# A change to a kernel

A Trainium2 kernel in raw Bass for eight cores. Each change is traced through the code before it is run; then its result is given, and at the end why.

## The inputs

From the reference program:

~~~python
kernel_name = 'mk_seq_postln_d1_jaxref_1024_0634b2'
def setup_inputs(seed: int = 0):
    np.random.seed(seed)
    _w = jnp.asarray
    def _L0_attn_setup():
        import jax, jax.numpy as jnp
        import numpy as np
        B, S, E, H, D = (2, 2048, 1024, 16, 64)
        key = jax.random.key(seed)
        ks = jax.random.split(key, 9)
        sc = 0.02
        return {'x': jax.random.normal(ks[0], (B, S, E), dtype=jnp.float32), 'Wq': jax.random.normal(ks[1], (H, E, D), dtype=jnp.float32) * sc, 'bq': jax.random.normal(ks[2], (H, D), dtype=jnp.float32) * sc, 'Wk': jax.random.normal(ks[3], (H, E, D), dtype=jnp.float32) * sc, 'bk': jax.random.normal(ks[4], (H, D), dtype=jnp.float32) * sc, 'Wv': jax.random.normal(ks[5], (H, E, D), dtype=jnp.float32) * sc, 'bv': jax.random.normal(ks[6], (H, D), dtype=jnp.float32) * sc, 'Wo': jax.random.normal(ks[7], (E, E), dtype=jnp.float32) * sc, 'bo': jax.random.normal(ks[8], (E,), dtype=jnp.float32) * sc}
    _L0_attn_in = _L0_attn_setup()
    def _L0_ffn_setup():
        import jax, jax.numpy as jnp
        import numpy as np
        DIM = 1024
        HIDDEN = 3072
        SCALE = 1.0 / 127.0
        def _dequant(w_int, dtype):
            return w_int.astype(dtype) * jnp.asarray(SCALE, dtype)
        key = jax.random.key(seed)
        k_x, k_g, k_u, k_d = jax.random.split(key, 4)
        x = jax.random.normal(k_x, (4, 2048, DIM), dtype=jnp.float32)
        w_gate = jax.random.randint(k_g, (HIDDEN, DIM), -127, 128, dtype=jnp.int32)
        w_up = jax.random.randint(k_u, (HIDDEN, DIM), -127, 128, dtype=jnp.int32)
        w_down = jax.random.randint(k_d, (DIM, HIDDEN), -127, 128, dtype=jnp.int32)
        return {'x': x, 'w_gate': w_gate, 'w_up': w_up, 'w_down': w_down}
    _L0_ffn_in = _L0_ffn_setup()
    _d = {
        "L0_attn_x": _L0_attn_in["x"],
        "L0_attn_Wq": _L0_attn_in["Wq"],
        "L0_attn_bq": _L0_attn_in["bq"],
        "L0_attn_Wk": _L0_attn_in["Wk"],
        "L0_attn_bk": _L0_attn_in["bk"],
        "L0_attn_Wv": _L0_attn_in["Wv"],
        "L0_attn_bv": _L0_attn_in["bv"],
        "L0_attn_Wo": _L0_attn_in["Wo"],
        "L0_attn_bo": _L0_attn_in["bo"],
        "L0_ffn_w_gate": _L0_ffn_in["w_gate"],
        "L0_ffn_w_up": _L0_ffn_in["w_up"],
        "L0_ffn_w_down": _L0_ffn_in["w_down"],
    }
    _x0 = _d["L0_attn_x"]
    _d["L0_attn_x"] = jax.random.normal(jax.random.fold_in(jax.random.key(seed), 1), (4, 4096, 1024), dtype=_x0.dtype)
    del _x0
    return _d
~~~

## The kernel

This version passes the check below. Parts that the changes do not touch are left out, as marked.

~~~python
import itertools
import numpy as np
import ml_dtypes
from contextlib import ExitStack
import concourse.bass as bass
import concourse.mybir as mybir
from concourse.bass_utils import run_bass_kernel_spmd
F32 = mybir.dt.float32
BF16 = mybir.dt.bfloat16
I32 = mybir.dt.int32
AF = mybir.ActivationFunctionType
ALU = mybir.AluOpType
SEQ, EMB, NHEAD, DHEAD, HID = 4096, 1024, 16, 64, 3072
NPAIR, NEC, NHC = 8, 8, 24
NTC = SEQ // 128
NQ = 2176
SCALE = 0.125
FS2 = 1.0 / (127.0 * 127.0)
EPS = 1e-5
NSLOT = 11
STEP = 2
LAG = 16
PROJECTED = 7
NROWS = 7
SBUF0 = 16512
KB = 1024
# ... lines 27 to 42 left out
        self.nset = sum(sets)
        self.parts = parts
        self.ny2 = ny2
    def key(self, q):
        for a, b in self.rows:
            if q < b - a:
                return a + q
            q -= b - a
ROLES = (Role(((768, 2944),), (9, 8), (384, 512), 3),
         Role(((0, 768), (2944, 4096)), (8, 7), (512, 448), 4))
class Plan:
    SCORES, PRODUCTS, CHANGE, EXP, MASK, EVICT, DIVIDE = 1, 0.28, 0.5, 4.7, 1.5, 5, 6
    def __init__(self, role):
        self.role = role
        self.quarters = []
        self.block_end = []
# ... lines 59 to 63 left out
                self.block_end.append(len(self.quarters) - 1)
        n = len(self.quarters)
        self.tiles = [range(h, min(h + 4, n)) for h in range(0, n, 4)]
        self.steps = -(-len(self.tiles) // STEP)
        self.masked = {}
        self.for_scores = {}
        self.for_products = {}
        self.need = {}
        for h, (p, b, kc, qt) in enumerate(self.quarters):
# ... lines 73 to 83 left out
        self.units = []
# ... lines 85 to 87 left out
        self.before = []
# ... lines 89 to 105 left out
        first = self._first_units()
# ... lines 107 to 111 left out
    def size(self, u):
        if u[0] == 'K':
            return self.role.xblocks[u[2]][1] // 64
        if u[0] == 'Q':
            return self.q_rows(u)[1] // 64
        if u[0] == 'V':
            return 4 * len(self.v_chunks(u))
        return dict(W=8, Y=24, T=2)[u[0]]
    def q_rows(self, u):
        return self.role.blocks[u[2]][:2] if u[1] == 0 else self.role.spans[u[2]]
    def v_chunks(self, u):
        return range(2 * u[2], min(2 * u[2] + 2, self.role.chunks))
    def diagonal(self, h):
        _, b, kc, qt = self.quarters[h]
        return kc == self.role.blocks[b][2] + qt
# ... lines 127 to 139 left out
    def _attention(self):
        n, nb = len(self.tiles), len(self.role.blocks)
# ... lines 142 to 149 left out
        for g in range(self.steps):
# ... lines 151 to 168 left out
            while queue or ready and (clock < begin + STEP * self.EXP or len(ready) > LAG):
# ... lines 170 to 181 left out
                elif may_u and not (may_p and border):
                    u, first, last = queue.pop(0)
                    if first == 0:
                        self._new(*u)
                        done = self.quarters[ready[0]] if ready else self.quarters[4 * STEP * g]
                        assert u[0] != 'V' or done[0] >= 2 * u[1] - 2, u
                        assert u[0] != 'W' or ('O', nb * 7 + u[1] // 2) in self.pe, u
                    no = self.unit_no[u]
                    self.pe.append(('U', (no, first, last)))
                    clock += last - first
# ... lines 192 to 206 left out
        done = {what for what in self.dve if what[0] == 'N'}
        self.late = [qt for g in sorted(norms) for qt in norms[g] if ('N', qt) not in done]
    def _first(self, h):
        return self.quarters[h][2:] == (0, 0)
    def _products(self, h):
        self.pe.append(('P', h))
        if h not in self.block_end:
            return None
        block = self.block_end.index(h)
        if block:
            self.pe.append(('O', block - 1))
        return block
    def _shares(self):
        out = {}
        nb = len(self.role.blocks)
        def last_step(p):
            return self.block_end[nb * p + nb - 1] // (4 * STEP)
        units = []
        for u, need in self.need.items():
            if u in self.unit_no:
                continue
            kind, a, i = u
            first = 0
            if kind in 'KQ' and a >= 2:
                first = last_step(a - 2)
            elif kind == 'V' and a >= 2:
                first = last_step(2 * a - 3) + 5
            units.append((first, need, u))
        begin = last_step(NPAIR - 2) + PROJECTED
        units = [(first, min(need, begin), u) for first, need, u in units]
        self._spread(out, sorted(units, key=lambda x: x[1]), range(begin))
        rows = []
        for qt in range(NROWS):
            first = self.block_end[nb * (NPAIR - 1) + qt // 2 + 1] // (4 * STEP) + 5
            rows += [(first, self.steps, ('W', qt, 0)), (first, self.steps, ('W', qt, 1))]
            if qt:
                rows.append((first, self.steps, ('T', qt - 1)))
        self._spread(out, rows, range(begin, self.steps))
        return out
    def _spread(self, out, units, steps):
        units = list(units)
        flow = [self.size(u) for _, _, u in units]
        left = 0
        needs = [need for _, need, _ in units]
        now, done = None, 0
        for g in steps:
            here = out[g] = []
            total, rate = 0, 0.0
            for need, size in zip(needs, flow):
                total += size
                rate = max(rate, total / max(need - g, 1))
            left += rate
            for k, size in enumerate(flow):
                part = min(size, rate)
                flow[k] -= part
                rate -= part
            while now or units:
                must = (now or units[0])[1] <= g + 1
                if not now:
                    may = [x for x in units if x[0] <= g]
                    if not may or left < 2 and not must:
                        break
                    now = may[0]
                    units.remove(now)
                size = self.size(now[2])
                share = size - done if must or left >= size - done - 2.5 or size < 8 else 4
                here.append((now[2], done, done + share))
                done += share
                left -= share
                if done < size:
                    break
                assert g < now[1], (g, now)
                now, done = None, 0
                if left < 8 and not (units and units[0][1] <= g + 1):
                    break
        assert not units and not now
    def _waves(self, *ws):
        for w in ws:
            self.pe.append(('G', w))
            self.act.append(('G', w))
            self.dve.append(('H', w))
    def _network(self):
        role, nb = self.role, len(self.block_end)
        ring = itertools.cycle((0, 2, 1))
        def unit(*u):
            self._unit(*u, bank=next(ring))
        unit('W', NROWS, 0)
        for h in self.late_p:
            block = self._products(h)
            if block is not None:
                self.dve.append(('D', block))
        for qt in self.late:
            if ('R', qt) not in self.act:
                self.act.append(('R', qt))
            self.dve.append(('N', qt))
        w = 0
        for qt in range(NROWS, role.nset):
            if qt > NROWS:
                unit('T', qt - 2)
                unit('W', qt, 0)
                self.dve.append(('N', qt - 1))
            unit('W', qt, 1)
            if qt == NROWS + 1:
                self.pe.append(('O', nb - 1))
                self.dve.append(('B', nb - 1))
            self._waves(w)
            self.act.append(('R', qt))
            w += 1
        unit('T', role.nset - 2)
        self.dve.append(('N', role.nset - 1))
        self._waves(w)
        unit('T', role.nset - 1)
        w += 1
        q0 = 0
        for half in range(2):
            self._waves(*range(w, self.pass_end[half] + 1))
            w = self.pass_end[half] + 1
            for qt in range(q0, q0 + role.sets[half]):
                unit('Y', qt, 0)
                if qt > q0:
                    self.dve.append(('N', role.nset + qt - 1))
                unit('Y', qt, 1)
                self.act.append(('R', role.nset + qt))
            self.dve.append(('N', role.nset + qt))
            q0 += role.sets[half]
    def _new(self, *unit, bank=0):
        no = self.unit_no[unit] = len(self.units)
        if unit[:2] not in {u[:2] for u in self.units}:
            self.first_of.add(unit)
        self.units.append(unit)
        self.bank.append(bank)
        self.before.append(self.last_in[bank])
        self.last_in[bank] = no
        return no
    def _unit(self, *unit, bank=0):
        u = self._new(*unit, bank=bank)
        self.pe.append(('U', (u, 0, self.size(unit))))
        self.dve.append(('E', u))
    def done(self, *unit):
        return self.unit_no[unit] + 1
    def all_done(self, kind, a):
        return max(no for no, u in enumerate(self.units) if u[:2] == (kind, a)) + 1
def build():
    nc = bass.Bass("TRN2", target_bir_lowering=False)
    es = ExitStack()
    d = {}
    for name, shape, dt in [
        ('x', (8, 128, NEC, 512), F32), ('xq', (NQ, EMB), F32),
        ('wq', (NPAIR, 128, NEC, 128), F32), ('wk', (NPAIR, 128, NEC, 128), F32),
        ('wv', (4, 128, NEC, 256), F32), ('wo', (128, NPAIR, EMB), F32),
        ('bq', (128, NPAIR), F32), ('bk', (128, NPAIR), F32),
        ('bo', (128, EMB), F32), ('bv', (128, NPAIR), F32),
        ('wg', (NHC, 128, NEC, 128), I32), ('wu', (NHC, 128, NEC, 128), I32),
        ('wd', (128, NHC, EMB), I32),
        ('mk', (128, 128), BF16), ('ident', (128, 128), BF16), ('role', (1, 1), I32),
    ]:
        d[name] = nc.dram_tensor(name, list(shape), dt, kind="ExternalInput").ap()
    y = nc.dram_tensor('y', [NQ, EMB], F32, kind="ExternalOutput").ap()
    es.enter_context(nc.sbuf_tensor('arena', [128, 207 * KB], mybir.dt.uint8))
    ps_s = [es.enter_context(nc.psum_tensor(f'ps_s{i}', [128, 2, 512], F32)) for i in range(3)]
    ps_u = es.enter_context(nc.psum_tensor('ps_u', [128, 512], F32))
    bank_o = es.enter_context(nc.psum_tensor('bank_o', [128, 512], F32))
    ps_o = bank_o[:, 0:260].rearrange("p (q h f) -> p q h f", q=2, h=2)
    ps_t = bank_o[:, 260:388].bitcast(BF16)
    unit_banks = [ps_u[:], ps_s[2][:, 0, :], ps_s[2][:, 1, :]]
    def sem(name):
        return es.enter_context(nc.semaphore(name))
    sem_const = sem('sem_const')
# ... lines 375 to 383 left out
    sem_bo = [sem(f'sem_bo{i}') for i in range(12)]
    sem_xq = [sem(f'sem_xq{i}') for i in range(12)]
    sem_unit = sem('sem_unit')
    sem_ev = sem('sem_ev')
    sem_s = sem('sem_s')
    sem_exp = sem('sem_exp')
    sem_mask = sem('sem_mask')
    sem_pv = sem('sem_pv')
    sem_block = sem('sem_block')
    sem_rec = sem('sem_rec')
    sem_o = sem('sem_o')
    sem_tr = sem('sem_tr')
    sem_ot = sem('sem_ot')
    sem_bn = sem('sem_bn')
    sem_mv = sem('sem_mv')
    sem_ln = sem('sem_ln')
# ... lines 400 to 406 left out
    def place(name, kb, shape, dt):
        return nc.alloc_sbuf_tensor_at(name, list(shape), dt, offset=SBUF0 + int(kb * KB))
    wgb = place('wgb', 80, [128, 4, NEC, 128], BF16)
    wub = place('wub', 88, [128, 4, NEC, 128], BF16)
    V2 = place('V2', 96, [128, 2, NTC, 4, 65], BF16)
# ... lines 412 to 416 left out
    xq_sb = [place(f'xq_sb{i}', kb, [128, EMB], F32)
             for i, kb in enumerate((160.5, 164.5, 191.5, 195.5, 199.5, 64, 68, 72, 76, 52, 56, 60))]
    PT = place('PT', 168.5, [128, NSLOT, 2, 512], BF16)
    o_nat = place('o_nat', 190.5, [128, 2, 2, 128], BF16)
    gs = place('gs', 203.5, [128, 2, 512], BF16)
    ident = place('ident_sb', 206, [128, 128], BF16)
    mask_sb = place('mask_sb', 206.25, [128, 128], BF16)
    rec = place('rec', 206.5, [128, 2, 2, 2], F32)
    bv_sb = place('bv_sb', 206.65625, [128, NPAIR], F32)
    bq_sb = place('bq_sb', 206.6875, [128, NPAIR], F32)
    bk_sb = place('bk_sb', 206.71875, [128, NPAIR], F32)
    eps_sb = place('eps_sb', 206.75, [128, 1], F32)
    st = place('st', 206.78125, [128, 2, 2, 6], F32)
    mv = place('mv', 206.875, [128, 2, 2], F32)
    ln_sb = place('ln_sb', 206.90625, [128, 2, 1], F32)
    rs = place('rs', 206.9375, [128, 2, 1], F32)
    consts = [('bq', bq_sb), ('bk', bk_sb), ('bv', bv_sb), ('mk', mask_sb), ('ident', ident)]
    def programs(r):
        role = ROLES[r]
        plan = Plan(role)
        nq, ny2, nblock = role.n, role.ny2, len(role.blocks)
        ntile = len(plan.tiles)
        rows_pass = 128 * max(role.sets)
        def place(name, kb, shape, dt):
            return nc.alloc_sbuf_tensor_at(f'{name}_{r}', list(shape), dt, offset=SBUF0 + int(kb * KB))
        o_allT = place('o_allT', 0, [128, NPAIR, nq], BF16)
# ... lines 443 to 451 left out
        def xT(ec, k, n):
            return x01[:, ec, k:k + n] if k + n <= 1024 else x2[:, ec, k - 1024:k + n - 1024]
        def hslot(hc):
            return (hc + 8) % NHC
        def pass_row(q):
            return q if q < 128 * role.sets[0] else q - 128 * role.sets[0]
        def xq_slot(qt):
            return qt if qt < 12 else qt - 8
        def block_rows(b):
            return b // nblock, *role.blocks[b % nblock][:2]
        def sync_program(sp):
            for qt in range(role.nset):
                if qt < 2:
                    sp.wait_ge(sem_unit, plan.all_done('V', 3))
                elif qt == 5:
                    sp.wait_ge(sem_unit, plan.all_done('K', 7))
                    sp.wait_ge(sem_unit, plan.all_done('Q', 7))
                elif qt >= 12:
                    sp.wait_ge(sem_ev, plan.done('W', xq_slot(qt), 1))
                sp.dma_start(xq_sb[xq_slot(qt)][:], d['bo']).then_inc(sem_bo[xq_slot(qt)], 16)
            for j in range(role.nset):
                sp.wait_ge(sem_n, role.nset + j + 1)
                sp.dma_start(y[j * 128:(j + 1) * 128], y2[:, j % ny2]).then_inc(sem_y[j % ny2], 16)
            for i in range(ny2):
                sp.wait_ge(sem_y[i], 16 * len(range(i, role.nset, ny2)))
        def gpsimd_program(pool):
            def load_qk(p):
                if p >= 2:
                    pool.wait_ge(sem_unit, plan.all_done('K', p - 2))
                    pool.wait_ge(sem_unit, plan.all_done('Q', p - 2))
                pool.dma_start(wk_sb[:, p % 2], d['wk'][p]).then_inc(sem_wk[p % 2], 16)
                pool.dma_start(wq_sb[:, p % 2], d['wq'][p]).then_inc(sem_wq[p % 2], 16)
            def load_v(g):
                if g >= 2:
                    pool.wait_ge(sem_unit, plan.all_done('V', g - 2))
                pool.dma_start(wv_sb[:, g % 2], d['wv'][g]).then_inc(sem_wv[g % 2], 16)
            def load_x(b):
                k, n = role.xblocks[b]
                pool.dma_start(x2[:, :, k - 1024:k + n - 1024], d['x'][b][:, :, 0:n]).then_inc(sem_xin[b], 16)
            def add_rows(qt):
                slot = xq_slot(qt)
                pool.wait_ge(sem_bo[slot], 16 * (qt // 12 + 1))
                pool.dma_start(xq_sb[slot][:], d['xq'][qt * 128:(qt + 1) * 128],
                               accum_op=ALU.add).then_inc(sem_xq[slot], 16)
            def load_gu(i):
                if i >= 4:
                    pool.wait_ge(sem_u, max(w for w, x in enumerate(plan.waves) if x[0] == i - 4) + 1)
                hc = i % NHC
                pool.dma_start(wgb[:, i % 4], d['wg'][hc]).then_inc(sem_wgu[i % 4], 16)
                pool.dma_start(wub[:, i % 4], d['wu'][hc]).then_inc(sem_wgu[i % 4], 16)
# ... lines 502 to 506 left out
            for a in range(2):
                pool.memset(V2[:, a, :, :, 64:65], 1.0).then_inc(sem_preset, 1)
            for b in range(3, len(role.xblocks)):
                load_x(b)
# ... lines 511 to 516 left out
            load_v(3)
            for p in range(4, NPAIR):
                load_qk(p)
            pool.wait_ge(sem_pv, plan.block_end[nblock * 6 - 1] // 4 + 1)
            pool.dma_start(wo_sb[:], d['wo']).then_inc(sem_wo, 16)
            for qt in range(5):
                add_rows(qt)
            pool.wait_ge(sem_unit, plan.all_done('K', 7))
            pool.wait_ge(sem_unit, plan.all_done('Q', 7))
            for i in range(4):
                load_gu(i)
            for qt in range(5, role.nset):
                add_rows(qt)
            def load_wd(c):
                pool.dma_start(wd_sb[:, 4 * c:4 * c + 4], d['wd'][:, 4 * c:4 * c + 4]).then_inc(sem_wd, 16)
            pool.wait_ge(sem_pv, ntile)
            for c in range(3):
                load_wd(c)
            pool.wait_ge(sem_tr, NPAIR * nblock)
            load_gu(4)
            for c in range(3, 6):
                load_wd(c)
                load_gu(2 + c)
            for i in range(8, 2 * NHC):
                load_gu(i)
        def tensor_program(pe):
            seen_exp = seen_ev = seen_o = seen_ot = 0
            def project(unit, ps, first, last):
                kind, a, i = unit
                size = plan.size(unit)
# ... lines 547 to 580 left out
            def rows_out(unit, ps, first, last):
                nonlocal seen_ot
                _, qt, half = unit
                if unit == ('W', 0, 0):
                    pe.wait_ge(sem_wo, 16)
                if nblock * 7 + qt // 2 + 1 > seen_ot:
                    seen_ot = nblock * 7 + qt // 2 + 1
                    pe.wait_ge(sem_ot, seen_ot)
                for hdc in range(first, last):
                    inst = pe.matmul(ps, o_allT[:, hdc, qt * 128:(qt + 1) * 128],
                                     wo_sb[:, hdc, half * 512:(half + 1) * 512],
                                     start=(hdc == 0), stop=(hdc == NPAIR - 1))
                return inst
            def block_out(b):
                nonlocal seen_o
                if b == 0:
                    pe.wait_ge(sem_const, 16 * len(consts))
                if b + 1 > seen_o:
                    seen_o = b + 1
                    pe.wait_ge(sem_o, b + 1)
                for i in range(block_rows(b)[2] // 128):
                    inst = pe.transpose(ps_t[:, i * 128:(i + 1) * 128], o_nat[:, b % 2, i, :], ident[:])
                inst.then_inc(sem_tr, 1)
            def transposed(qt, ps):
                pe.wait_ge(sem_n, qt + 1)
                out = ps.bitcast(BF16).rearrange("p (e k) -> p e k", k=128)
                for ec in range(NEC):
                    inst = pe.transpose(out[:, ec, :], x1[:, qt, ec * 128:(ec + 1) * 128], ident[:])
                return inst
            def down(unit, ps):
                _, qt, half = unit
                if qt == 0 and half == 0:
                    pe.wait_ge(sem_wd, 16 * 6)
                if half == 0:
                    last = max(w for w, (i, q, n) in enumerate(plan.waves)
                               if q <= 128 * qt + 127 < q + n and i % NHC == NHC - 1)
                    pe.wait_ge(sem_h, last + 1)
                q = pass_row(128 * qt)
                for hc in range(NHC):
# ... lines 620 to 623 left out
            def scores(m):
                nonlocal seen_exp, seen_ev
                if m - 2 > seen_exp:
                    seen_exp = m - 2
                    pe.wait_ge(sem_exp, m - 2)
                if m == 2 and plan.nfirst > seen_ev:
                    seen_ev = plan.nfirst
                    pe.wait_ge(sem_ev, plan.nfirst)
                h = plan.tiles[m][0]
                while h <= plan.tiles[m][-1]:
                    p, b, kc, qt = plan.quarters[h]
                    n = 2 if h < plan.tiles[m][-1] and plan.quarters[h + 1][:3] == (p, b, kc) else 1
                    for k in range(n):
                        for u in plan.for_scores.get(h + k, ()):
                            if plan.done(*u) > seen_ev:
                                seen_ev = plan.done(*u)
                                pe.wait_ge(sem_ev, plan.done(*u))
                    c, q = 128 * (h % 4), role.blocks[b][0] + 128 * qt
                    for i in range(2):
                        rows = slice(64 * i, 64 * i + 64)
                        inst = pe.matmul(ps_s[m % 3][:, i, c:c + 128 * n],
                                         K2T[rows, p % 2, kc * 128:(kc + 1) * 128],
                                         Q2T[rows, p % 2, q:q + 128 * n],
                                         start=True, stop=True, tile_position=(64 * i, 0))
                    h += n
                inst.then_inc(sem_s, 1)
            def products(h):
                nonlocal seen_exp, seen_ev, seen_o
                p, b, kc, qt = plan.quarters[h]
                m = h // 4
                if h == 0:
                    pe.wait_ge(sem_preset, 3)
                if kc == 0 and qt == 0 and nblock * p + b > seen_o:
                    seen_o = nblock * p + b
                    pe.wait_ge(sem_o, nblock * p + b)
                for u in plan.for_products.get(h, ()):
                    if plan.done(*u) > seen_ev:
                        seen_ev = plan.done(*u)
                        pe.wait_ge(sem_ev, plan.done(*u))
                if plan.diagonal(h):
                    if not any(plan.diagonal(k) for k in range(4 * m, h)):
                        seen_exp = max(seen_exp, m + 1)
                        pe.wait_ge(sem_mask, plan.masked[m] + 1)
                elif m + 1 > seen_exp:
                    seen_exp = m + 1
                    pe.wait_ge(sem_exp, m + 1)
                c = 128 * (h % 4)
                for k in range(2):
                    inst = pe.matmul(ps_o[:, qt, k, :], PT[:, m % NSLOT, k, c:c + 128],
                                     V2[:, (p // 2) % 2, kc, 2 * (p % 2) + k, :],
                                     start=(kc == 0 and qt == 0 and k == 0),
                                     stop=plan.diagonal(h), skip_group_check=True)
                if h == plan.block_end[0]:
                    inst.then_inc(sem_block, 1)
                if h == plan.tiles[m][-1]:
                    inst.then_inc(sem_pv, 1)
            def wave(w):
                nonlocal seen_ev
                i, q, n = plan.waves[w]
                hc = i % NHC
                if w == 0:
                    pe.wait_ge(sem_exp, ntile)
                if w == min(k for k, x in enumerate(plan.waves) if x[0] == i):
                    pe.wait_ge(sem_wgu[i % 4], 32 * (i // 4 + 1))
                if hc == 0 and plan.done('T', (q + n - 1) // 128) > seen_ev:
                    seen_ev = plan.done('T', (q + n - 1) // 128)
                    pe.wait_ge(sem_ev, seen_ev)
                if w >= 2:
                    pe.wait_ge(sem_silu, w - 1)
                for ec in range(NEC):
                    inst = pe.matmul(ps_s[w % 2][:, 0, 0:n], wgb[:, i % 4, ec, :], x1T[:, ec, q:q + n],
                                     start=(ec == 0), stop=(ec == NEC - 1))
                inst.then_inc(sem_g, 1)
                if w >= 2:
                    pe.wait_ge(sem_h, w - 1)
                for ec in range(NEC):
                    inst = pe.matmul(ps_s[w % 2][:, 1, 0:n], wub[:, i % 4, ec, :], x1T[:, ec, q:q + n],
                                     start=(ec == 0), stop=(ec == NEC - 1))
                inst.then_inc(sem_u, 1)
            for what, no in plan.pe:
                if what == 'U':
                    no, first, last = no
                    unit, ps = plan.units[no], unit_banks[plan.bank[no]]
                    if first == 0 and plan.before[no] is not None and plan.before[no] + 1 > seen_ev:
                        seen_ev = plan.before[no] + 1
                        pe.wait_ge(sem_ev, seen_ev)
                    if first == 0 and plan.bank[no] and no >= plan.nfirst:
                        pe.wait_ge(sem_exp, ntile)
                    if unit[0] == 'W':
                        inst = rows_out(unit, ps, first, last)
# ... lines 714 to 719 left out
                    if last == plan.size(unit):
                        inst.then_inc(sem_unit, 1)
                elif what == 'S':
                    scores(no)
                elif what == 'P':
                    products(no)
                elif what == 'O':
                    block_out(no)
                else:
                    wave(no)
        def scalar_program(act):
            act.wait_ge(sem_preset, 3)
            for what, no in plan.act:
                if what == 'X':
                    act.wait_ge(sem_s, no + 1)
                    if no >= NSLOT:
                        act.wait_ge(sem_pv, no - NSLOT + 1)
                    act.activation(PT[:, no % NSLOT], ps_s[no % 3][:], AF.Exp,
                                   scale=SCALE).then_inc(sem_exp, 1)
                elif what == 'R':
                    act.wait_ge(sem_mv, no + 1)
                    act.activation(ln_sb[:, no % 2], mv[:, no % 2, 1:2], AF.Ln,
                                   bias=eps_sb[:]).then_inc(sem_ln, 1)
                    act.wait_ge(sem_ln, no + 1)
                    act.activation(rs[:, no % 2], ln_sb[:, no % 2], AF.Exp,
                                   scale=-0.5).then_inc(sem_rs, 1)
                else:
                    act.wait_ge(sem_g, no + 1)
                    if no >= 2:
                        act.wait_ge(sem_h, no - 1)
                    n = plan.waves[no][2]
                    act.activation(gs[:, no % 2, 0:n], ps_s[no % 2][:, 0, 0:n], AF.Silu,
                                   scale=1.0 / 127.0).then_inc(sem_silu, 1)
        def vector_program(dve):
            def project(unit, ps):
                kind, a, i = unit
                if kind == 'K':
                    k, n = role.xblocks[i]
                    dve.tensor_scalar(K2T[:, a % 2, k:k + n], ps[:, 0:n],
                                      bk_sb[:, a:a + 1], None, ALU.add).then_inc(sem_ev, 1)
                elif kind == 'Q':
                    q, n = plan.q_rows(unit)
                    dve.tensor_scalar(Q2T[:, a % 2, q:q + n], ps[:, 0:n],
                                      bq_sb[:, a:a + 1], None, ALU.add).then_inc(sem_ev, 1)
                else:
                    c = plan.v_chunks(unit)
                    dve.tensor_copy(V2[:, a % 2, c[0]:c[-1] + 1, :, 0:64],
                                    ps[:, 0:256 * len(c)].rearrange("p (c h f) -> p c h f", h=4, f=64)
                                    ).then_inc(sem_ev, 1)
            def rows_in(b):
                dve.wait_ge(sem_tr, b + 1)
                p, q, n = block_rows(b)
                dve.tensor_scalar(o_allT[:, p, q:q + n], ps_t[:, 0:n], bv_sb[:, p:p + 1], None,
                                  ALU.add).then_inc(sem_ot, 1)
            def normalised(b):
                if b:
                    dve.wait_ge(sem_tr, b)
                else:
                    dve.wait_ge(sem_block, 1)
                n = block_rows(b)[2] // 128
                dve.reciprocal(rec[:, b % 2, 0:n], ps_o[:, 0:n, :, 64]).then_inc(sem_rec, 1)
                if b:
                    rows_in(b - 1)
                dve.wait_ge(sem_rec, b + 1)
                dve.tensor_mul(o_nat[:, b % 2, 0:n].rearrange("p q (h f) -> p q h f", f=64),
                               ps_o[:, 0:n, :, 0:64],
                               rec[:, b % 2, 0:n].unsqueeze(3).broadcast_to([128, n, 2, 64])).then_inc(sem_o, 1)
            def statistics(row, half, norm):
                dve.bn_stats(st[:, norm % 2, half, :], row).then_inc(sem_bn, 1)
                if half == 1:
                    dve.wait_ge(sem_bn, 2 * norm + 2)
                    dve.bn_aggr(mv[:, norm % 2, :], st[:, norm % 2]).then_inc(sem_mv, 1)
            def rows_out(unit, ps, no):
                _, qt, half = unit
                cols = slice(half * 512, (half + 1) * 512)
                if half == 0:
                    dve.wait_ge(sem_xq[xq_slot(qt)], 16 * (qt // 12 + 1))
                    if qt >= 2:
                        dve.wait_ge(sem_n, qt - 1)
                dve.tensor_add(y1[:, qt % 2, cols], ps, xq_sb[xq_slot(qt)][:, cols]).then_inc(sem_ev, 1)
                dve.wait_ge(sem_ev, no + 1)
                statistics(y1[:, qt % 2, cols], half, qt)
            def down(unit, ps, no):
                _, qt, half = unit
                cols = slice(half * 512, (half + 1) * 512)
                if half == 0 and qt >= ny2:
                    dve.wait_ge(sem_y[qt % ny2], 16 * (qt // ny2))
                dve.scalar_tensor_tensor(y2[:, qt % ny2, cols], ps, FS2, x1[:, qt, cols],
                                         ALU.mult, ALU.add).then_inc(sem_ev, 1)
                dve.wait_ge(sem_ev, no + 1)
                statistics(y2[:, qt % ny2, cols], half, role.nset + qt)
            dve.wait_ge(sem_const, 16 * len(consts))
            for what, no in plan.dve:
                if what == 'E':
                    unit, ps = plan.units[no], unit_banks[plan.bank[no]]
                    dve.wait_ge(sem_unit, no + 1)
                    if unit[0] == 'W':
                        rows_out(unit, ps, no)
                    elif unit[0] == 'T':
                        qt = unit[1]
                        dve.tensor_copy(x1T[:, :, qt * 128:(qt + 1) * 128],
                                        ps.bitcast(BF16).rearrange("p (e k) -> p e k", k=128)
                                        ).then_inc(sem_ev, 1)
                    elif unit[0] == 'Y':
                        down(unit, ps, no)
                    else:
                        project(unit, ps)
                elif what == 'M':
                    dve.wait_ge(sem_exp, no + 1)
                    for h in plan.tiles[no]:
                        if plan.diagonal(h):
                            c = 128 * (h % 4)
                            part = PT[:, no % NSLOT, :, c:c + 128]
                            inst = dve.tensor_mul(part, part, mask_sb[:].unsqueeze(1).broadcast_to([128, 2, 128]))
                    inst.then_inc(sem_mask, 1)
                elif what == 'D':
                    normalised(no)
                elif what == 'B':
                    rows_in(no)
                elif what == 'N':
                    dve.wait_ge(sem_rs, no + 1)
                    if no < role.nset:
# ... lines 842 to 846 left out
                else:
# ... lines 848 to 850 left out
                    if no == plan.pass_end[0] + 1:
                        dve.wait_ge(sem_unit, plan.done('Y', role.sets[0] - 1, 1))
                    q = pass_row(q)
                    dve.tensor_mul(hT[:, hslot(i % NHC), q:q + n], ps_s[no % 2][:, 1, 0:n],
# ... lines 855 to 857 left out
    with nc.Block() as block:
        @block.sync
        def _(sp):
            for name, dst in consts:
                sp.dma_start(dst[:], d[name]).then_inc(sem_const, 16)
            role = sp.alloc_register('role_sp')
            sp.reg_load(role, d['role'][0:1, 0:1])
            with sp.If_eq(role, 0):
                roles[0][0](sp)
            with sp.Else():
                roles[1][0](sp)
        @block.gpsimd
        def _(pool):
            role = pool.alloc_register('role_pool')
            pool.reg_load(role, d['role'][0:1, 0:1])
            pool.dma_start(wk_sb[:, 0], d['wk'][0]).then_inc(sem_wk[0], 16)
            for i in range(4):
                ecs = slice(2 * i, 2 * i + 2)
                pool.dma_start(x01[:, ecs, 0:512], d['x'][0][:, ecs, :]).then_inc(sem_x0[i], 16)
            pool.dma_start(wv_sb[:, 0], d['wv'][0]).then_inc(sem_wv[0], 16)
            pool.dma_start(wq_sb[:, 0], d['wq'][0]).then_inc(sem_wq[0], 16)
            pool.dma_start(x01[:, :, 512:1024], d['x'][1]).then_inc(sem_xin[1], 16)
            pool.memset(eps_sb[:], EPS).then_inc(sem_preset, 1)
            with pool.If_eq(role, 0):
                roles[0][1](pool)
            with pool.Else():
                roles[1][1](pool)
        @block.tensor
        def _(pe):
            role = pe.alloc_register('role_pe')
            pe.reg_load(role, d['role'][0:1, 0:1])
            with pe.If_eq(role, 0):
                roles[0][2](pe)
            with pe.Else():
                roles[1][2](pe)
        @block.scalar
        def _(act):
            role = act.alloc_register('role_act')
            act.reg_load(role, d['role'][0:1, 0:1])
            with act.If_eq(role, 0):
                roles[0][3](act)
            with act.Else():
                roles[1][3](act)
        @block.vector
        def _(dve):
            role = dve.alloc_register('role_dve')
            dve.reg_load(role, d['role'][0:1, 0:1])
            with dve.If_eq(role, 0):
                roles[0][4](dve)
            with dve.Else():
                roles[1][4](dve)
    es.close()
    return nc
def _prep_shared(inp):
# ... lines 912 to 916 left out
    bq = np.asarray(inp['L0_attn_bq'], np.float32)
    bk = np.asarray(inp['L0_attn_bk'], np.float32)
    bv = np.asarray(inp['L0_attn_bv'], np.float32)
    bo = np.asarray(inp['L0_attn_bo'], np.float32)
# ... lines 921 to 923 left out
    def qk_tiles(W):
        fm = np.ascontiguousarray(np.transpose(W, (1, 0, 2)).reshape(EMB, EMB))
        out = np.empty((NPAIR, 128, NEC, 128), np.float32)
        for p in range(NPAIR):
            blk = fm[:, 128 * p:128 * (p + 1)]
            out[p] = blk.reshape(NEC, 128, 128).transpose(1, 0, 2)
        return np.ascontiguousarray(out)
    sh = {}
# ... lines 932 to 938 left out
    sh['bq'] = np.ascontiguousarray(bq.reshape(NPAIR, 128).T)
    sh['bk'] = np.ascontiguousarray(bk.reshape(NPAIR, 128).T)
    sh['bo'] = np.ascontiguousarray(np.broadcast_to(bo.reshape(1, EMB), (128, EMB)))
    sh['bv'] = np.ascontiguousarray(bv.reshape(NPAIR, 128).T)
    sh['wg'] = np.ascontiguousarray(
        wg.reshape(NHC, 128, NEC, 128).transpose(0, 3, 2, 1))
    sh['wu'] = np.ascontiguousarray(
# ... lines 946 to 950 left out
def own_rows(r):
    return np.concatenate([np.arange(a, b) for a, b in ROLES[r].rows])
# ... lines 953 to 955 left out
    sh = _prep_shared(inp)
# ... lines 957 to 975 left out
~~~

## The check

Each version is built for the chip and then run in the instruction-level simulator with its race detector on. The run must end, and the outputs must be finite and agree with the reference within bounds. A version can fail by a data race, a semaphore race, a deadlock, NaN or inf, wrong values, a read of memory that it has not written, or a refusal by the build. The simulator fills memory that was never written with NaN and refuses most reads of bytes that still belong to an earlier tile.

## Change 1, to the kernel above

~~~diff
--- before.py
+++ after.py
@@ -64,6 +64,8 @@
                 self.block_end.append(len(self.quarters) - 1)
         n = len(self.quarters)
         self.tiles = [range(h, min(h + 4, n)) for h in range(0, n, 4)]
+        ends = sorted({t[-1] for t in self.tiles} | set(self.block_end))
+        self.pv_count = {h: i + 1 for i, h in enumerate(ends)}
         self.steps = -(-len(self.tiles) // STEP)
         self.masked = {}
         self.for_scores = {}
@@ -185,7 +187,7 @@
                         self._new(*u)
                         done = self.quarters[ready[0]] if ready else self.quarters[4 * STEP * g]
                         assert u[0] != 'V' or done[0] >= 2 * u[1] - 2, u
-                        assert u[0] != 'W' or ('O', nb * 7 + u[1] // 2) in self.pe, u
+                        assert u[0] != 'W' or ('P', self.block_end[nb * 7 + u[1] // 2]) in self.pe, u
                     no = self.unit_no[u]
                     self.pe.append(('U', (no, first, last)))
                     clock += last - first
@@ -212,10 +214,7 @@
         self.pe.append(('P', h))
         if h not in self.block_end:
             return None
-        block = self.block_end.index(h)
-        if block:
-            self.pe.append(('O', block - 1))
-        return block
+        return self.block_end.index(h)
     def _shares(self):
         out = {}
         nb = len(self.role.blocks)
@@ -237,7 +236,7 @@
         self._spread(out, sorted(units, key=lambda x: x[1]), range(begin))
         rows = []
         for qt in range(NROWS):
-            first = self.block_end[nb * (NPAIR - 1) + qt // 2 + 1] // (4 * STEP) + 5
+            first = self.block_end[nb * (NPAIR - 1) + qt // 2] // (4 * STEP) + 6
             rows += [(first, self.steps, ('W', qt, 0)), (first, self.steps, ('W', qt, 1))]
             if qt:
                 rows.append((first, self.steps, ('T', qt - 1)))
@@ -286,7 +285,7 @@
             self.act.append(('G', w))
             self.dve.append(('H', w))
     def _network(self):
-        role, nb = self.role, len(self.block_end)
+        role = self.role
         ring = itertools.cycle((0, 2, 1))
         def unit(*u):
             self._unit(*u, bank=next(ring))
@@ -306,9 +305,6 @@
                 unit('W', qt, 0)
                 self.dve.append(('N', qt - 1))
             unit('W', qt, 1)
-            if qt == NROWS + 1:
-                self.pe.append(('O', nb - 1))
-                self.dve.append(('B', nb - 1))
             self._waves(w)
             self.act.append(('R', qt))
             w += 1
@@ -355,7 +351,7 @@
         ('wq', (NPAIR, 128, NEC, 128), F32), ('wk', (NPAIR, 128, NEC, 128), F32),
         ('wv', (4, 128, NEC, 256), F32), ('wo', (128, NPAIR, EMB), F32),
         ('bq', (128, NPAIR), F32), ('bk', (128, NPAIR), F32),
-        ('bo', (128, EMB), F32), ('bv', (128, NPAIR), F32),
+        ('bo', (128, EMB), F32), ('bv', (128, 4, 256), F32),
         ('wg', (NHC, 128, NEC, 128), I32), ('wu', (NHC, 128, NEC, 128), I32),
         ('wd', (128, NHC, EMB), I32),
         ('mk', (128, 128), BF16), ('ident', (128, 128), BF16), ('role', (1, 1), I32),
@@ -367,7 +363,6 @@
     ps_u = es.enter_context(nc.psum_tensor('ps_u', [128, 512], F32))
     bank_o = es.enter_context(nc.psum_tensor('bank_o', [128, 512], F32))
     ps_o = bank_o[:, 0:260].rearrange("p (q h f) -> p q h f", q=2, h=2)
-    ps_t = bank_o[:, 260:388].bitcast(BF16)
     unit_banks = [ps_u[:], ps_s[2][:, 0, :], ps_s[2][:, 1, :]]
     def sem(name):
         return es.enter_context(nc.semaphore(name))
@@ -389,11 +384,10 @@
     sem_exp = sem('sem_exp')
     sem_mask = sem('sem_mask')
     sem_pv = sem('sem_pv')
-    sem_block = sem('sem_block')
+    sem_bv = sem('sem_bv')
     sem_rec = sem('sem_rec')
     sem_o = sem('sem_o')
-    sem_tr = sem('sem_tr')
-    sem_ot = sem('sem_ot')
+    sem_ot = [sem(f'sem_ot{i}') for i in range(2)]
     sem_bn = sem('sem_bn')
     sem_mv = sem('sem_mv')
     sem_ln = sem('sem_ln')
@@ -421,8 +415,8 @@
     gs = place('gs', 203.5, [128, 2, 512], BF16)
     ident = place('ident_sb', 206, [128, 128], BF16)
     mask_sb = place('mask_sb', 206.25, [128, 128], BF16)
+    bv_sb = place('bv_sb', 199.5, [128, 4, 256], F32)
     rec = place('rec', 206.5, [128, 2, 2, 2], F32)
-    bv_sb = place('bv_sb', 206.65625, [128, NPAIR], F32)
     bq_sb = place('bq_sb', 206.6875, [128, NPAIR], F32)
     bk_sb = place('bk_sb', 206.71875, [128, NPAIR], F32)
     eps_sb = place('eps_sb', 206.75, [128, 1], F32)
@@ -430,7 +424,7 @@
     mv = place('mv', 206.875, [128, 2, 2], F32)
     ln_sb = place('ln_sb', 206.90625, [128, 2, 1], F32)
     rs = place('rs', 206.9375, [128, 2, 1], F32)
-    consts = [('bq', bq_sb), ('bk', bk_sb), ('bv', bv_sb), ('mk', mask_sb), ('ident', ident)]
+    consts = [('bq', bq_sb), ('bk', bk_sb), ('mk', mask_sb), ('ident', ident)]
     def programs(r):
         role = ROLES[r]
         plan = Plan(role)
@@ -459,11 +453,26 @@
             return qt if qt < 12 else qt - 8
         def block_rows(b):
             return b // nblock, *role.blocks[b % nblock][:2]
+        def ot_count(b):
+            return 16 * sum(block_rows(i)[2] // 128 for i in range(b % 2, b + 1, 2))
         def sync_program(sp):
-            for qt in range(role.nset):
-                if qt < 2:
-                    sp.wait_ge(sem_unit, plan.all_done('V', 3))
-                elif qt == 5:
+            def rows_in(b):
+                sp.wait_ge(sem_o, b + 1)
+                p, q, n = block_rows(b)
+                for i in range(n // 128):
+                    sp.dma_start(o_allT[:, p, q + 128 * i:q + 128 * i + 128], o_nat[:, b % 2, i, :],
+                                 transpose=True).then_inc(sem_ot[b % 2], 16)
+            for qt in (2, 3):
+                sp.dma_start(xq_sb[qt][:], d['bo']).then_inc(sem_bo[qt], 16)
+            for b in range(6 * nblock):
+                rows_in(b)
+            sp.wait_ge(sem_ev, plan.all_done('V', 3))
+            for qt in (0, 1, 4):
+                sp.dma_start(xq_sb[qt][:], d['bo']).then_inc(sem_bo[qt], 16)
+            for b in range(6 * nblock, NPAIR * nblock):
+                rows_in(b)
+            for qt in range(5, role.nset):
+                if qt == 5:
                     sp.wait_ge(sem_unit, plan.all_done('K', 7))
                     sp.wait_ge(sem_unit, plan.all_done('Q', 7))
                 elif qt >= 12:
@@ -517,9 +526,9 @@
             load_v(3)
             for p in range(4, NPAIR):
                 load_qk(p)
-            pool.wait_ge(sem_pv, plan.block_end[nblock * 6 - 1] // 4 + 1)
+            pool.wait_ge(sem_pv, plan.pv_count[plan.block_end[nblock * 6 - 1]])
             pool.dma_start(wo_sb[:], d['wo']).then_inc(sem_wo, 16)
-            for qt in range(5):
+            for qt in (2, 3, 0, 1, 4):
                 add_rows(qt)
             pool.wait_ge(sem_unit, plan.all_done('K', 7))
             pool.wait_ge(sem_unit, plan.all_done('Q', 7))
@@ -529,11 +538,12 @@
                 add_rows(qt)
             def load_wd(c):
                 pool.dma_start(wd_sb[:, 4 * c:4 * c + 4], d['wd'][:, 4 * c:4 * c + 4]).then_inc(sem_wd, 16)
-            pool.wait_ge(sem_pv, ntile)
+            pool.wait_ge(sem_pv, len(plan.pv_count))
             for c in range(3):
                 load_wd(c)
-            pool.wait_ge(sem_tr, NPAIR * nblock)
             load_gu(4)
+            for i in range(2):
+                pool.wait_ge(sem_ot[i], ot_count(len(plan.block_end) - 1 - (len(plan.block_end) - 1 - i) % 2))
             for c in range(3, 6):
                 load_wd(c)
                 load_gu(2 + c)
@@ -583,24 +593,17 @@
                 _, qt, half = unit
                 if unit == ('W', 0, 0):
                     pe.wait_ge(sem_wo, 16)
-                if nblock * 7 + qt // 2 + 1 > seen_ot:
-                    seen_ot = nblock * 7 + qt // 2 + 1
-                    pe.wait_ge(sem_ot, seen_ot)
+                b = nblock * 7 + qt // 2
+                if b >= seen_ot:
+                    seen_ot = b + 1
+                    if qt < 2:
+                        pe.wait_ge(sem_ot[(b - 1) % 2], ot_count(b - 1))
+                    pe.wait_ge(sem_ot[b % 2], ot_count(b))
                 for hdc in range(first, last):
                     inst = pe.matmul(ps, o_allT[:, hdc, qt * 128:(qt + 1) * 128],
                                      wo_sb[:, hdc, half * 512:(half + 1) * 512],
                                      start=(hdc == 0), stop=(hdc == NPAIR - 1))
                 return inst
-            def block_out(b):
-                nonlocal seen_o
-                if b == 0:
-                    pe.wait_ge(sem_const, 16 * len(consts))
-                if b + 1 > seen_o:
-                    seen_o = b + 1
-                    pe.wait_ge(sem_o, b + 1)
-                for i in range(block_rows(b)[2] // 128):
-                    inst = pe.transpose(ps_t[:, i * 128:(i + 1) * 128], o_nat[:, b % 2, i, :], ident[:])
-                inst.then_inc(sem_tr, 1)
             def transposed(qt, ps):
                 pe.wait_ge(sem_n, qt + 1)
                 out = ps.bitcast(BF16).rearrange("p (e k) -> p e k", k=128)
@@ -673,9 +676,7 @@
                                      V2[:, (p // 2) % 2, kc, 2 * (p % 2) + k, :],
                                      start=(kc == 0 and qt == 0 and k == 0),
                                      stop=plan.diagonal(h), skip_group_check=True)
-                if h == plan.block_end[0]:
-                    inst.then_inc(sem_block, 1)
-                if h == plan.tiles[m][-1]:
+                if h in plan.pv_count:
                     inst.then_inc(sem_pv, 1)
             def wave(w):
                 nonlocal seen_ev
@@ -723,8 +724,6 @@
                     scores(no)
                 elif what == 'P':
                     products(no)
-                elif what == 'O':
-                    block_out(no)
                 else:
                     wave(no)
         def scalar_program(act):
@@ -733,7 +732,7 @@
                 if what == 'X':
                     act.wait_ge(sem_s, no + 1)
                     if no >= NSLOT:
-                        act.wait_ge(sem_pv, no - NSLOT + 1)
+                        act.wait_ge(sem_pv, plan.pv_count[plan.tiles[no - NSLOT][-1]])
                     act.activation(PT[:, no % NSLOT], ps_s[no % 3][:], AF.Exp,
                                    scale=SCALE).then_inc(sem_exp, 1)
                 elif what == 'R':
@@ -763,23 +762,18 @@
                                       bq_sb[:, a:a + 1], None, ALU.add).then_inc(sem_ev, 1)
                 else:
                     c = plan.v_chunks(unit)
-                    dve.tensor_copy(V2[:, a % 2, c[0]:c[-1] + 1, :, 0:64],
-                                    ps[:, 0:256 * len(c)].rearrange("p (c h f) -> p c h f", h=4, f=64)
-                                    ).then_inc(sem_ev, 1)
-            def rows_in(b):
-                dve.wait_ge(sem_tr, b + 1)
-                p, q, n = block_rows(b)
-                dve.tensor_scalar(o_allT[:, p, q:q + n], ps_t[:, 0:n], bv_sb[:, p:p + 1], None,
-                                  ALU.add).then_inc(sem_ot, 1)
+                    if unit == ('V', 0, 0):
+                        dve.wait_ge(sem_bv, 16)
+                    dve.tensor_add(V2[:, a % 2, c[0]:c[-1] + 1, :, 0:64],
+                                   ps[:, 0:256 * len(c)].rearrange("p (c h f) -> p c h f", h=4, f=64),
+                                   bv_sb[:, a].rearrange("p (h f) -> p h f", f=64).unsqueeze(1)
+                                   .broadcast_to([128, len(c), 4, 64])).then_inc(sem_ev, 1)
             def normalised(b):
-                if b:
-                    dve.wait_ge(sem_tr, b)
-                else:
-                    dve.wait_ge(sem_block, 1)
+                dve.wait_ge(sem_pv, plan.pv_count[plan.block_end[b]])
                 n = block_rows(b)[2] // 128
                 dve.reciprocal(rec[:, b % 2, 0:n], ps_o[:, 0:n, :, 64]).then_inc(sem_rec, 1)
-                if b:
-                    rows_in(b - 1)
+                if b >= 2:
+                    dve.wait_ge(sem_ot[b % 2], ot_count(b - 2))
                 dve.wait_ge(sem_rec, b + 1)
                 dve.tensor_mul(o_nat[:, b % 2, 0:n].rearrange("p q (h f) -> p q h f", f=64),
                                ps_o[:, 0:n, :, 0:64],
@@ -834,8 +828,6 @@
                     inst.then_inc(sem_mask, 1)
                 elif what == 'D':
                     normalised(no)
-                elif what == 'B':
-                    rows_in(no)
                 elif what == 'N':
                     dve.wait_ge(sem_rs, no + 1)
                     if no < role.nset:
@@ -860,6 +852,7 @@
         def _(sp):
             for name, dst in consts:
                 sp.dma_start(dst[:], d[name]).then_inc(sem_const, 16)
+            sp.dma_start(bv_sb[:], d['bv']).then_inc(sem_bv, 16)
             role = sp.alloc_register('role_sp')
             sp.reg_load(role, d['role'][0:1, 0:1])
             with sp.If_eq(role, 0):
@@ -939,7 +932,7 @@
     sh['bq'] = np.ascontiguousarray(bq.reshape(NPAIR, 128).T)
     sh['bk'] = np.ascontiguousarray(bk.reshape(NPAIR, 128).T)
     sh['bo'] = np.ascontiguousarray(np.broadcast_to(bo.reshape(1, EMB), (128, EMB)))
-    sh['bv'] = np.ascontiguousarray(bv.reshape(NPAIR, 128).T)
+    sh['bv'] = np.ascontiguousarray(np.broadcast_to(bv.reshape(1, 4, 256), (128, 4, 256)))
     sh['wg'] = np.ascontiguousarray(
         wg.reshape(NHC, 128, NEC, 128).transpose(0, 3, 2, 1))
     sh['wu'] = np.ascontiguousarray(
~~~

### Trace

1. The diff, in order.
- `pv_count` numbers every tile end and block end; the `W` assert now looks for the block's last product.
- `_products` drops the `'O'` entries; the `first` of the row units shifts; `_network` drops `'O'`/`'B'`.
- `bv` becomes [128, 4, 256] F32; `ps_t` goes.
- `sem_block` and `sem_tr` go, `sem_bv` comes, `sem_ot` becomes two semaphores.
- `bv_sb` moves to 199.5 KB and leaves `consts`.
- SP issues DMA transposes from `o_nat` to `o_allT`, interleaved with the `bo` loads in a new order.
- Pool waits on new `sem_pv` counts, adds rows in order 2, 3, 0, 1, 4, and waits on `sem_ot`.
- PE loses `block_out`; `rows_out` waits on `sem_ot`; `products` increments `sem_pv` at each `pv_count` entry.
- ACT uses `pv_count`; DVE adds `bv` to V and waits for the transposes before it rewrites `o_nat`.
- The host broadcasts `bv`.

2. `sem_pv` counts. Tiles end at 3, 7, 11 and so on; `ends` is the sorted union with the block ends, without repeats. If a block ended at h=14 it would be count 4, and tile end 15 count 5. `if h in plan.pv_count` increments once per entry, and matmuls complete in program order. ACT's wait for tile `no - NSLOT`, Pool's `len(plan.pv_count)` and DVE's block wait all use the same map, so the numbering agrees.

3. Is `ps_o` overwritten while DVE reads it? `normalised(b)` waits for the block's last product. The next block's first product waits `sem_o >= nblock*p+b`, incremented by the multiply that follows the reciprocal. One bank, one engine at a time: closed.

4. Can the count on a `sem_ot` be filled by a later block? Block b sends one or two DMAs, 16 each, on `sem_ot[b % 2]`. Block b+2's DMAs wait `sem_o >= b+3`, and that multiply follows `dve.wait_ge(sem_ot[b % 2], ot_count(b))`. For b=0 with two tiles the value is 32 before block 2 adds anything. Only full totals are awaited, so no partial count is trusted.

5. Is the transpose legal? The Trainium skill's DMA page asks for HWDGE, a 2-byte dtype, an SBUF destination, partitions in a multiple of 16 and 32-byte alignment. SP issues it; both sides are BF16 of 128 by 128; column offsets are multiples of 256 bytes, rows of `o_allT` are 4352 or 3840 bytes, `SBUF0` is 32 times 516, and `o_nat` starts at 190.5 KB. All transposes come from SP, hence one stream. Plain Pool DMAs beside it need nothing.

6. `bv_sb`: 4*256*4 = 4096 bytes, 199.5 to 203.5 KB, exactly `xq_sb[4]`. The first V add waits `sem_bv >= 16`. The `bo` load into slot 4 follows `sp.wait_ge(sem_ev, plan.all_done('V', 3))`, and DVE raises `sem_ev` in unit order, so the last reader is finished. Slots 2 and 3 (191.5 to 199.5) now load at the start; `PT` ends at 190.5 and `o_nat` at 191.5, so no printed buffer is there, though placements in lines 412-416 are left out. The add has one PSUM input and one SBUF input, which is legal.

7. Algebra: each softmax row sums to one after division, so a bias on V gives the same output bias. Column 64 keeps its ones. The flat 1024 biases split as 4 groups of 256, matching `wv`'s groups.

8. Removed `pe.wait_ge(sem_const, ...)`: the remaining PE reader of `ident` is `transposed`, which waits `sem_n`, raised by DVE after its opening wait on `sem_const`. Ordered.

9. SP order against DVE order. SP now runs: slots 2, 3; `rows_in(0 .. 6*nblock-1)`; slots 0, 1, 4; `rows_in(6*nblock .. 8*nblock-1)`; only then `for qt in range(5, role.nset)`. So who needs slots 5, 6 and 7, and when?
- `rows_in(8*nblock-1)` starts with `sp.wait_ge(sem_o, 8*nblock)`.
- `sem_o` reaches that value only in DVE's `normalised` of the last block.
- `xq_sb[7]` gets `bo` from SP after that; Pool's `add_rows(7)` waits `sem_bo[7] >= 16` and then raises `sem_xq[7]`.
- DVE's `rows_out` for `('W', 7, 0)` has `dve.wait_ge(sem_xq[xq_slot(qt)], 16 * (qt // 12 + 1))`, that is `sem_xq[7] >= 16`.

10. Which comes first in `plan.dve`? `_network` begins with `unit('W', NROWS, 0)`, NROWS=7, and `_unit` appends `('E', u)` at once. Only afterwards does `for h in self.late_p` call `_products` and append `('D', block)`. If the final quarter is in `late_p`, DVE stops at the eviction of W 7 half 0, waiting for an addition that waits for SP, which waits for `sem_o`, which DVE raises later. DVE is a strict FIFO, so nothing passes. The filling of `late_p` is in left-out lines of `_attention`.

11. Does an earlier unit close the cycle too, without `late_p`? `_shares` spreads W rows 0 to 6 over `range(begin, self.steps)`, inside the attention. W 5 depends on block `7*nblock+2` and W 6 on `7*nblock+3`. For role 0, 2176 rows give 17 tiles, hence about nine blocks of at most 256 rows, and the last is index 8. Row units may begin 6 steps after their block, which lets W 5 be reached well before the last block ends. Its eviction waits `sem_xq[5]`, again loaded only after all transposes. The original SP loaded slots 5 and up after only the K7 and Q7 waits, independent of `sem_o`, so this dependence is new. The exact position of the `'E'` entries lies in left-out lines, but the loop shape (`ready` may hold up to LAG=16 quarters) and the `'D'` handling in `_network` point to the last block being divided there.

12. Remaining place: Pool adds 2, 3, 0, 1, 4 after the `wo` wait. SP reaches slots 0, 1, 4 after block 6*nblock-1, whose transposes need only DVE, so no second cycle arises there.

13. Weighing: counts, the bias move and the transposes hold. The `bo` loads for slots 5 and up stand behind the last `rows_in`, while DVE needs them before it divides the last block. That wait cycle holds on any schedule with this program order. The forecast is a hang near the end of the attention.

Verdict before the run: it deadlocks (chance of passing: 6 in 100).

### Result

The version deadlocked.

~~~text
DeadlockException: Deadlock detected!
simulate(): machine quiescent with 5 timeline(s) still parked — deadlock:
  Core 0: DVE waits for SP, SP waits for DVE.
  The program has branches, so an instruction said to be still to come may never run.
  Core 0: DVE is stuck at I-31719 (EventSemaphore, just before kernel.py:778): sem_ot0 (Sem158) is 816 and must be >= 848. SP I-273 (DmaTransposeAnt, kernel.py:463) would add 16, but comes 5 instructions after I-268, where SP is stuck; 80 more instructions would add to it.
  Core 0: SP is stuck at I-268 (EventSemaphore, just before kernel.py:471): sem_ev (Sem150) is 122 and must be >= 131. DVE I-31723 (TensorScalarPtr, kernel.py:757) would add 1, but comes 4 instructions after I-31719, where DVE is stuck; 348 more instructions would add to it.
  Core 0: PE is stuck at I-8414 (EventSemaphore, just before kernel.py:675): sem_o (Sem157) is 56 and must be >= 57. DVE I-31721 (TensorTensor, kernel.py:778) would add 1, but comes 2 instructions after I-31719, where DVE is stuck; 79 more instructions would add to it.
  Core 0: ACT is stuck at I-28142 (EventSemaphore, just before kernel.py:736): sem_s (Sem151) is 402 and must be >= 403. PE I-8443 (Matmult, kernel.py:647) would add 1, but comes 29 instructions after I-8414, where PE is stuck; 653 more instructions would add to it.
  Core 0: PL is stuck at I-680 (EventSemaphore, just before kernel.py:503): sem_bo0 (Sem125) is 0 and must be >= 16. SP I-269 (DMACopy, kernel.py:471) would add 16, but comes 1 instruction after I-268, where SP is stuck; 1 more instruction would add to it.
~~~

## Trying a fix

SP stands before the slot-0 `bo` load: `sem_ev` is 122, `plan.all_done('V', 3)` asks 131. DVE stands in `normalised(56)` (`sem_o` is 56): `sem_ot0` is 816, `ot_count(54)` is 848. With `nblock` 9, `rows_in(54)` follows SP's wait, so both wait. V group 3 serves pairs 6 and 7; its last chunks come due only during pair 6, blocks 54 to 62. Step 12 overlooked this; PE, ACT and Pool are stuck behind it. The change set it off by queueing transposes and `bo` loads on SP. The loads of slots 5 up, behind every `rows_in`, are the same slip (steps 9 to 11). A repair can free transposes from load waits and loads from transposes. Pool already waits for `bo` before adding; loading there mends both.

~~~diff
--- before.py
+++ after.py
@@ -463,20 +463,6 @@
                     sp.dma_start(o_allT[:, p, q + 128 * i:q + 128 * i + 128], o_nat[:, b % 2, i, :],
                                  transpose=True).then_inc(sem_ot[b % 2], 16)
-            for qt in (2, 3):
-                sp.dma_start(xq_sb[qt][:], d['bo']).then_inc(sem_bo[qt], 16)
-            for b in range(6 * nblock):
+            for b in range(NPAIR * nblock):
                 rows_in(b)
-            sp.wait_ge(sem_ev, plan.all_done('V', 3))
-            for qt in (0, 1, 4):
-                sp.dma_start(xq_sb[qt][:], d['bo']).then_inc(sem_bo[qt], 16)
-            for b in range(6 * nblock, NPAIR * nblock):
-                rows_in(b)
-            for qt in range(5, role.nset):
-                if qt == 5:
-                    sp.wait_ge(sem_unit, plan.all_done('K', 7))
-                    sp.wait_ge(sem_unit, plan.all_done('Q', 7))
-                elif qt >= 12:
-                    sp.wait_ge(sem_ev, plan.done('W', xq_slot(qt), 1))
-                sp.dma_start(xq_sb[xq_slot(qt)][:], d['bo']).then_inc(sem_bo[xq_slot(qt)], 16)
             for j in range(role.nset):
                 sp.wait_ge(sem_n, role.nset + j + 1)
@@ -500,4 +486,7 @@
             def add_rows(qt):
                 slot = xq_slot(qt)
+                if qt >= 12:
+                    pool.wait_ge(sem_ev, plan.done('W', slot, 1))
+                pool.dma_start(xq_sb[slot][:], d['bo']).then_inc(sem_bo[slot], 16)
                 pool.wait_ge(sem_bo[slot], 16 * (qt // 12 + 1))
                 pool.dma_start(xq_sb[slot][:], d['xq'][qt * 128:(qt + 1) * 128],
@@ -529,4 +518,5 @@
             pool.wait_ge(sem_pv, plan.pv_count[plan.block_end[nblock * 6 - 1]])
             pool.dma_start(wo_sb[:], d['wo']).then_inc(sem_wo, 16)
+            pool.wait_ge(sem_ev, plan.all_done('V', 3))
             for qt in (2, 3, 0, 1, 4):
                 add_rows(qt)
~~~

SP's transposes now wait only for `sem_o`. Pool waits for V 3, for K 7 and Q 7, and for the old reader of a reused slot before each `bo` load, as its additions did in the passing kernel, and each addition still follows its load's full 16. The W, V and K loads precede these waits, so no cycle appears there. The main risk is a second fault hidden so far: the end of the attention and the earlier `W` rows have not run yet. Chance of passing: 77 in 100.

The patched version passed the check.

The pass, in the simulator and not on a chip, confirms that the wait cycle is gone. The patch cures it, keeping the SP transposes and the V bias. Given up: the early `bo` loads of slots 2 and 3, which now wait for V 3, and `bo` loads running ahead of Pool's additions. `nblock` 9 and when V 3's chunks come due rest on left-out lines. Moving slots 5 up was not tested alone.

## Why change 1 failed

An in-order queue may wait only for work that needs nothing queued behind that wait. SP's V 3 wait broke this once transposes stood after it and DVE's rewrite of `o_nat` waited for them. Before the change PE made the transposes, so nothing that the V 3 units needed stood behind SP's wait for them. A chip would hang too, since the cycle is in the program's own in-order waits.

The trace in hindsight. The outcome was right, but by a wrong cause: steps 9 to 11 blame slots 5 and up behind the last `rows_in`. Step 12 cleared the real place: "whose transposes need only DVE, so no second cycle arises there". The transposes after that wait are the ones missing. Step 13 is false with "near the end of the attention": the stop is at block 56, in pair 6 of 0 to 7. Step 11's "after only the K7 and Q7 waits" is false too: the original SP also waited for V3 at `qt < 2`, and for `sem_ev` from slot reuse at `qt >= 12`. Steps 10 and 11 rest on left-out lines, though step 13 states their cycle as certain; it is likely real but was not run. The patched version removes it as well, by loading from Pool. Its pass supports steps 2 to 8 in the simulator only, without the SP loads of slots 2, 3 and 4 in step 6.

To carry over. When work moves onto an in-order queue that already carries waits, check each wait there against the consumer of the work behind it: here DVE needed block 54's transpose before it reached the last of the V3 evictions that SP awaited.
